# Transformer layer: cross-attention, gated expert feed-forward, norms, in split-precision matmuls

A Trainium2 kernel in raw Bass, and a series of changes to it. Each change is traced through the code, then its result is given.

The kernel runs four blocks of 512 tokens, and each block streams 82 weight units through two slots chosen by `u % 2`. For each unit the sync engine loads `w_st`, the scalar engine copies a rounded high half into `w_hi`, GPSIMD subtracts to form the low half in `w_lo`, and the tensor engine forms three products per chunk. The semaphores `w_loaded`, `w_hi_done` and `w_ready` order these stages, and `unit_used` holds a slot's rewrite until the tensor engine has used its old unit. `Count.at` turns a block index and an in-block count into a semaphore value, so each such semaphore must rise by exactly its declared count, times its step, for every block that another follows. Results leave eight PSUM banks under `full` and `read` semaphores.

## The inputs

The reference program's inputs, by name, type and shape:

~~~text
x: float32 [8, 256, 1024]
ctx_4096: float32 [8, 256, 1024]
g_xattn: float32 [1]
g_ffn: float32 [1]
L0_xattn_Wq: float32 [1536, 1024]
L0_xattn_Wk: float32 [384, 1024]
L0_xattn_Wv: float32 [384, 1024]
L0_xattn_Wo: float32 [1024, 1536]
L0_ffn_gate_w: float32 [1024, 8]
L0_ffn_up_w: float32 [1024, 2048]
L0_ffn_down_w: float32 [2048, 1024]
L0_ffn_fc1_w: float32 [1024, 512]
L0_ffn_fc2_w: float32 [512, 1024]
L0_ffn_expert_w: float32 [512, 512]
L0_ffn_ln_gamma: float32 [1024]
L0_ffn_ln_beta: float32 [1024]
~~~

## The kernel

This version passes the check below. Parts that the changes do not touch are left out, as marked.

~~~python
from contextlib import ExitStack
import concourse.bass as bass
from concourse import mybir
from concourse.alu_op_type import AluOpType as ALU
F32 = mybir.dt.float32
F32R = mybir.dt.float32r
ACT = mybir.ActivationFunctionType
AX = mybir.AxisListType
BATCH, SEQ, DIM = 8, 256, 1024
KV, GROUP, HD = 4, 4, 96
INT, LAT, EXPERTS = 2048, 512, 8
EPS = 1e-5
SCALE = float(HD) ** -0.5
P = 128
TOK = 512
BLOCKS = BATCH * SEQ // TOK
BPB = TOK // SEQ
TT = TOK // P
KC = DIM // P
HT = 3
OT = KV * HT
UT = INT // P
LT = LAT // P
HALF = DIM // 2
KVW = HT * P + KV * HD
GPAD = 66
DC = (LT + UT) // 2
MXW = TT * GROUP + P - GROUP
U_CTX = 0
U_Q00 = U_CTX + KC
U_X = U_Q00 + 1
U_Q = U_X + KC - 1
U_O = U_Q + KV * HT
U_FC1 = U_O + 2 * (OT // 2)
U_UP0 = U_FC1 + LT
U_EXP = U_UP0 + 2
U_UP2 = U_EXP + LT // 2
U_DOWN = U_UP2 + UT - 2
UNITS = U_DOWN + 2 * DC
assert UNITS % 2 == 0
UNIT_UP = [U_UP0, U_UP0 + 1] + [U_UP2 + j for j in range(UT - 2)]
EARLY = 4
PRING = 6
NBANK = 8
def steps_main():
    s = [("kv", 0, kc) for kc in range(KC)] + [("q", 0, 0)] + [("kv", 1, kc) for kc in range(KC)]
    s += [("q", 0, 1), ("max", 0, 0), ("max", 0, 1), ("q", 0, 2), ("max", 0, 2), ("max", 0, 3), ("q", 1, 0),
          ("maxT", 0), ("q", 1, 1)]
    for g in range(KV):
        n = g + 1
        if g == 0:
            order = [("max", n, 0), ("score", g, 0), ("q", n, 2), ("max", n, 1), ("score", g, 1), ("pv", g, 0),
                     ("max", n, 2), ("score", g, 2), ("pv", g, 1)]
        elif n < KV:
            order = [("max", n, 0), ("score", g, 0), ("q", n, 1), ("pv", g, 0), ("max", n, 1), ("score", g, 1),
                     ("q", n, 2), ("max", n, 2), ("score", g, 2), ("pv", g, 1)]
        else:
# ... lines 58 to 72 left out
STEPS = steps_main()
def riders():
    r = {("q", 0, 2): [(h, tt, 4 * h + tt) for h in (0, 1) for tt in range(TT)],
         ("q", 1, 0): [(2, tt, 1 + tt) for tt in range(TT)] + [(3, tt, 4 + tt) for tt in range(TT)]}
    r = {s: [(("max", 0, h, tt), at) for h, tt, at in v] for s, v in r.items()}
    r["q", 1, 1] = [(("maxT", 0), 2)]
    for g in range(KV - 1):
        for n in range(4):
            r["score", g, n] = [(("max", g + 1, n, tt), min(tt + 1, 3)) for tt in range(TT)]
    return r
RIDERS = riders()
# ... lines 84 to 125 left out
def t32_order(s):
    return s[1] if s[0] == "up" and s[1] < 2 else 2 + s[1] if s[0] == "exp" else LT + s[1]
def vector_steps():
    s = list(STEPS)
    for k in range(1, len(s)):
        if s[k][0] == "max" and (s[k - 1][0] == "pv" or s[k - 1] in (("q", 1, 1), ("q", 2, 2), ("q", 3, 2))):
            s[k - 1], s[k] = s[k], s[k - 1]
    s.remove(("pv", KV - 1, 3))
    s.insert(s.index(("o", 0, 1)) + 1, ("pv", KV - 1, 3))
    for n in range(1, KV):
        s.remove(("maxT", n))
        s.insert(s.index(("q", n + 1, 0) if n + 1 < KV else ("pv", n - 1, 2)), ("maxT", n))
    return s
LO_DVE = [k for k in range(KV * 16) if k in (1, 3, 5, 7) or k - (KV - 1) * 16 in (3, 7, 15)]
LO_POOL = [k for k in range(KV * 16 + LT + UT) if k not in LO_DVE]
VECTOR_STEPS = vector_steps()
BANK, FILLS = bank_plan()
MEAN_LINKS = 4
AHEAD_LINKS = 2 + 2 * (1 + MEAN_LINKS)
DVE_LINKS = 2 * KV * 4 + 4 * (1 + MEAN_LINKS) + TT + 2 + 3
FILLS_AHEAD = [1] * NBANK
assert NBANK == KC
def fill(block, job):
    b, k = BANK[job]
    if isinstance(block, str):
        return job[1], 1
    if isinstance(block, int) and block == BLOCKS - 1 and job[:2] == ("down", 1):
        k -= KC // 4
    return b, block * FILLS[b] + (FILLS_AHEAD[b] + k)
# ... lines 155 to 185 left out
def split_plan():
    plan = {}
    for k, s in enumerate(STEPS):
        u = U_EXP + s[1] // 2 if s[0] == "exp" and s[1] % 2 else None if s[0] == "exp" else unit_of(s)
        if u is None or s[0] == "up":
            continue
        if s[0] == "q":
            follows = next(x for x in STEPS[k + 1:] if x[0] not in ("max", "maxT"))
            s = follows if follows[0] == "score" else s
        plan.setdefault(s, []).append(u + 2)
    return plan
SPLITS = split_plan()
ENDS = unit_ends()
COUNTED = [u for u in range(UNITS) if u not in ENDS]
class Count:
    def __init__(self, sem, per, credit=0, step=1):
        self.sem, self.per, self.credit, self.step = sem, per, credit, step
    def at(self, block, k):
        return block * (self.per * self.step) + (self.credit + k * self.step)
def layer_kernel(nc, x, ctxT, g_x, g_f, w_kv, w_q, w_o, w_fc1, w_exp, w_up, w_down, w_gate, gamma, beta, out):
    ctx = ExitStack()
    with ctx:
        sem = lambda name: ctx.enter_context(nc.semaphore(name))
        base = (nc.sbuf_base + 31) // 32 * 32
        top = [base]
        def region(size):
            at = top[0]
            top[0] += (size + 31) // 32 * 32
            return at
        def place(name, shape, dtype, at):
            return nc.alloc_sbuf_tensor_at(name, shape, dtype, offset=at)
# ... lines 217 to 278 left out
        rstd = place("rstd", [P, TT], F32, region(32))
        logits = place("logits", [P, TT, EXPERTS], F32, region(128))
        top8 = place("top8", [P, TT, EXPERTS], F32, region(128))
        r_sum = place("r_sum", [P, TT], F32, region(32))
        nmr = place("nmr", [P, TT], F32, region(32))
        tg = place("tg", [P, 2], F32, region(32))
        assert top[0] <= nc.sbuf_usable_end, top[0] - nc.sbuf_usable_end
        o_part = lambda hi, t: ((oe_hi if hi else oe_lo)[:, t, :] if t < EARLY else
                                (o_hi if hi else o_lo)[:, t - EARLY, :])
        q_hi, q_lo = [qb_hi, qa_hi], [qb_lo, qa_lo]
        bank = [ctx.enter_context(nc.psum_tensor(f"bank{b}", [P, TOK], F32)) for b in range(NBANK)]
        full = [sem(f"bank_full{b}") for b in range(NBANK)]
        read = [sem(f"bank_read{b}") for b in range(NBANK)]
        w_loaded = [Count(sem(f"w_loaded{s}"), UNITS // 2, step=16) for s in range(2)]
        w_hi_done = Count(sem("w_hi_done"), UNITS)
        w_ready = Count(sem("w_ready"), UNITS)
        w_used = Count(sem("w_used"), len(COUNTED))
        c_loaded = [Count(sem(f"c_loaded{s}"), KC // 2, step=16) for s in range(2)]
        c_hi_done = Count(sem("c_hi_done"), KC)
        c_ready = Count(sem("c_ready"), KC)
        x_loaded = [Count(sem(f"x_loaded{t}"), 1, step=16) for t in range(TT)]
        xn_ready = Count(sem("xn_ready"), TT)
        xn2_ready = Count(sem("xn2_ready"), TT - 1)
        xn2_last = Count(sem("xn2_last"), 1)
        ln2_scales = Count(sem("ln2_scales"), 2)
        x1_hi = Count(sem("x1_hi"), KC)
        x2_hi = Count(sem("x2_hi"), KC)
        kv_hi = Count(sem("kv_hi"), 2 * (HT + TT))
        ones_ready = Count(sem("ones_ready"), 2)
        q_hi_done = Count(sem("q_hi_done"), KV * HT)
        p_used = Count(sem("p_used"), KV * 4 * 3)
# ... lines 310 to 334 left out
        block = ctx.enter_context(nc.Block())
        def waited(eng):
            eng.sem_inc(waits_ended, 1)
        def over_blocks(eng, body):
            with eng.Fori(0, BLOCKS - 1) as i:
                body(i, False)
            body(BLOCKS - 1, True)
        def unit_dram(u):
            if u == U_Q00:
                return w_q[0], DIM
            if u <= U_Q:
                return w_kv[u - U_CTX if u < U_Q00 else u - U_X], KVW
            if u < U_O:
                return w_q[u - U_Q], DIM
            if u < U_FC1:
                return w_o[u - U_O], DIM
            if u < U_UP0:
                return w_fc1[u - U_FC1], DIM
            if U_EXP <= u < U_UP2:
                return w_exp[u - U_EXP], DIM
            if u < U_DOWN:
                return w_up[UNIT_UP.index(u)], DIM
            return w_down[u - U_DOWN], DIM
        def unit_used(eng, i, u):
            if u in ENDS:
                b, v = fill(i, ENDS[u])
                eng.wait_ge(full[b], v)
            else:
                eng.wait_ge(w_used.sem, w_used.at(i, COUNTED.index(u) + 1))
        def lo_done(eng, i, k):
            done, tiles = (lo_ready_dve, LO_DVE) if k in LO_DVE else (lo_ready, LO_POOL)
            eng.wait_ge(done.sem, done.at(i, tiles.index(k) + 1))
        def late_tiles(c):
            return range(2 * c + 2, min(2 * c + 4, OT)) if c else ()
        def may_split(u, last):
            return u < UNITS or not last
        @block.sync
        def _(sp):
            def load_unit(i, u, ahead=None):
                src, n = unit_dram(u)
                if ahead is None:
                    sp.wait_ge(w_ready.sem, w_ready.at(i, u + 1 - 2))
                sp.dma_start(w_st[:, u % 2, 0:n], src).then_inc(w_loaded[u % 2].sem, 16)
            def load_ctx(i, kc):
                if kc >= 2:
                    sp.wait_ge(c_ready.sem, c_ready.at(i, kc + 1 - 2))
                    waited(sp)
                sp.dma_start(c_st[:, kc % 2, :], ctxT[i, kc]).then_inc(c_loaded[kc % 2].sem, 16)
            def load_rows(i):
                for tt in range(TT):
                    sp.dma_start(rows[:, tt, :], x_rows[i, tt]).then_inc(x_loaded[tt].sem, 16)
            sp.dma_start(rows[:, 0, :], x_rows[0, 0]).then_inc(x_loaded[0].sem, 16)
            sp.dma_start(tg[:, 0:1], g_x.partition_broadcast(P)).then_inc(small_loaded, 16)
            sp.dma_start(tg[:, 1:2], g_f.partition_broadcast(P)).then_inc(small_loaded, 16)
            sp.dma_start(gate_st[:, :, :], w_gate).then_inc(small_loaded, 16)
            for tt in range(1, TT):
                sp.dma_start(rows[:, tt, :], x_rows[0, tt]).then_inc(x_loaded[tt].sem, 16)
            load_ctx(0, 0)
            load_unit(0, 0, ahead=True)
            load_ctx(0, 1)
            load_unit(0, 1, ahead=True)
            HEAD = KC
# ... lines 397 to 399 left out
            def store(i, tt):
                sp.wait_ge(y_ready.sem, y_ready.at(i, tt + 1))
                waited(sp)
                sp.dma_start(out_rows[i, tt], y[:, tt, :]).then_inc(out_stored.sem, 16)
            def body(i, last):
                for u in range(HEAD, UNITS):
                    load_unit(i, u)
                    if U_O + 2 <= u < U_O + 2 + TT:
                        tt = u - (U_O + 2)
                        b, v = fill(i, ("pv", KV - 1, 3))
                        sp.wait_ge(full[b], v)
                        waited(sp)
                        sp.dma_start(x2[:, tt, :], x_rows[i, tt]).then_inc(xres_loaded[tt].sem, 16)
                    if u == U_FC1 - 2:
                        sp.wait_ge(o_ready.sem, o_ready.at(i, OT - EARLY))
                        sp.dma_start(gam[:, :], gamma.partition_broadcast(P)).then_inc(gb_loaded.sem, 16)
                        sp.dma_start(bet[:, :], beta.partition_broadcast(P)).then_inc(gb_loaded.sem, 16)
                    if u == U_DOWN - 4 and not last:
                        b, v = fill(i, ("exp", LT - 1))
                        sp.wait_ge(read[b], v + 1)
                        waited(sp)
                        load_rows(i + 1)
                if not last:
                    unit_used(sp, i, UNITS - 4)
                    waited(sp)
                    for u in range(HEAD):
                        load_ctx(i + 1, u)
# ... lines 427 to 429 left out
                else:
                    for tt in range(TT):
                        store(i, tt)
                    sp.wait_ge(out_stored.sem, out_stored.at(i, TT))
            over_blocks(sp, body)
        @block.scalar
        def _(act):
            copy = lambda o, i_: nc.scalar.activation(o, i_, ACT.Copy)
            def split_w(i, u, ahead=None):
                n = unit_dram(u % UNITS)[1]
                if ahead is None:
                    unit_used(act, i, u - 2)
                i, u = (i, u) if u < UNITS else (i + 1, u - UNITS)
                act.wait_ge(w_loaded[u % 2].sem, w_loaded[u % 2].at(i, u // 2 + 1))
                copy(w_hi[:, u % 2, 0:n], w_st[:, u % 2, 0:n]).then_inc(w_hi_done.sem, 1)
            def split_c(i, kc):
                act.wait_ge(c_loaded[kc % 2].sem, c_loaded[kc % 2].at(i, kc // 2 + 1))
                if kc >= 2:
                    unit_used(act, i, U_CTX + kc - 2)
                copy(c_hi[:, kc % 2, :], c_st[:, kc % 2, :]).then_inc(c_hi_done.sem, 1)
            def when_full(i, job):
                b, v = fill(i, job)
                act.wait_ge(full[b], v)
                return b
            def prob_used(i, k):
                if k % 4 == 3:
                    when_full(i, ("pv", k // 16, k // 4 % 4))
                else:
                    act.wait_ge(p_used.sem, p_used.at(i, k // 4 * 3 + k % 4 + 1))
            def guess_rstd(i, k, tt=slice(0, TT)):
                act.wait_ge(var_ready.sem, var_ready.at(i, k))
                nc.scalar.activation(rstd0[:, tt], var[:, tt], ACT.Ln).then_inc(lnvar_done.sem, 1)
                act.wait_ge(lnvar_done.sem, lnvar_done.at(i, k))
                nc.scalar.activation(rstd0[:, tt], rstd0[:, tt], ACT.Exp, scale=-0.5).then_inc(rstd_guess.sem, 1)
            def layernorm2(tt):
                nc.scalar.activation(rows[:, tt, :], x2[:, tt, :], ACT.Identity, bias=nmr[:, tt:tt + 1],
                                     scale=rstd[:, tt:tt + 1]).then_inc(xn2_ready.sem, 1)
# ... lines 467 to 479 left out
            def body(i, last):
                for s in STEPS:
# ... lines 482 to 552 left out
                        n = t32_order(s)
                        b = when_full(i, s)
                        if kind == "up":
                            lo_done(act, i, KV * 16 + n - 2)
                            nc.scalar.activation(t32[:, n % 2, :], bank[b][:, :], ACT.Relu).then_inc(relu_done.sem, 1)
                        if kind == "up" and may_split(u + 2, last):
                            split_w(i, u + 2)
                        b, v = fill(i, s)
                        act.wait_ge(read[b], v + 1)
                        dst = moe_hi[:, s[1], :] if kind == "exp" else h_hi[:, s[1], :]
                        copy(dst, t32[:, n % 2, :]).then_inc(t_hi_done.sem, 1)
                    elif kind == "down" and s[2] == DC - 1:
                        for tt in range(TT):
                            b = when_full(i, ("down", s[1], tt))
                            copy(y[:, tt, s[1] * HALF:(s[1] + 1) * HALF], bank[b][:, :]).then_inc(read[b], 1)
                            if s[1] == 1 and last:
                                guess_rstd(i, 3 + tt, slice(tt, tt + 1))
                    if kind == "o" and s[1:] == (1, OT // 2 - 2):
                        guess_rstd(i, 1, slice(0, 2))
                        act.wait_ge(ln2_scales.sem, ln2_scales.at(i, 1))
                        act.wait_ge(o_ready.sem, o_ready.at(i, OT - EARLY))
                        for tt in range(2):
                            layernorm2(tt)
                    if kind == "o" and s[1:] == (1, OT // 2 - 1):
                        guess_rstd(i, 2, slice(2, 4))
                        act.wait_ge(ln2_scales.sem, ln2_scales.at(i, 2))
                        layernorm2(2)
                    for v in SPLITS.get(s, ()):
                        if may_split(v, last):
                            split_w(i, v)
                    if kind == "kv" and s[1] == 0 and s[2] + 2 < KC:
                        split_c(i, s[2] + 2)
                    if kind == "down" and s[1] == 1 and s[2] >= DC - 2 and not last:
                        split_c(i + 1, s[2] - (DC - 2))
                    if kind == "down" and s[1:] == (0, 1) and not last:
                        guess_rstd(i, 3)
                    if kind == "down" and s[1:] == (1, DC - 1) and not last:
                        guess_rstd(i, 4)
            over_blocks(act, body)
        @block.gpsimd
        def _(pool):
            def lo(out_, x32, hi):
                return nc.gpsimd.tensor_tensor(out_, x32, hi.bitcast(F32), ALU.subtract)
            def split_w(i, u):
                i, u = (i, u) if u < UNITS else (i + 1, u - UNITS)
                n = unit_dram(u)[1]
                pool.wait_ge(w_hi_done.sem, w_hi_done.at(i, u + 1))
                lo(w_lo[:, u % 2, 0:n], w_st[:, u % 2, 0:n], w_hi[:, u % 2, 0:n]).then_inc(w_ready.sem, 1)
            def split_c(i, kc):
                pool.wait_ge(c_hi_done.sem, c_hi_done.at(i, kc + 1))
                lo(c_lo[:, kc % 2, :], c_st[:, kc % 2, :], c_hi[:, kc % 2, :]).then_inc(c_ready.sem, 1)
            pool.sem_inc(out_stored.sem, out_stored.credit)
            for b in range(NBANK):
                pool.sem_inc(read[b], 1)
            nc.gpsimd.memset(ident[:, :], 0.0).then_inc(zeroed, 1)
            nc.gpsimd.memset(gate_w[:, :, :].bitcast(F32), 0.0).then_inc(zeroed, 1)
            pool.wait_ge(zeroed, 2)
            nc.gpsimd.affine_select(out=ident[:, :], in_=ident[:, :], compare_op=ALU.not_equal, fill=1.0, base=0,
                                    pattern=[[-1, P]], channel_multiplier=1).then_inc(ident_ready, 1)
            pool.wait_ge(gate_hi_done, 1)
            lo(gate_w[:, :, 32:32 + EXPERTS], gate_st[:, :, :], gate_w[:, :, 0:EXPERTS]).then_inc(gate_ready, 1)
            for n in range(2):
                split_c(0, n)
                split_w(0, n)
            def body(i, last):
                for s in STEPS:
                    kind, u = s[0], unit_of(s)
# ... lines 620 to 636 left out
                    elif s == ("pv", KV - 2, 2):
                        for t in range(EARLY):
                            pool.wait_ge(o_hi_done.sem, o_hi_done.at(i, t + 1))
                            lo(o_part(False, t), o32[:, t, :], o_part(True, t)).then_inc(oe_ready.sem, 1)
                    elif kind == "gate":
                        b, v = fill(i, ("ln2T", KC - 1))
# ... lines 643 to 645 left out
                    elif kind in ("exp", "up"):
                        n = t32_order(s)
                        pool.wait_ge(t_hi_done.sem, t_hi_done.at(i, n + 1))
                        hi, dst = (moe_hi, moe_lo) if kind == "exp" else (h_hi, h_lo)
                        lo(dst[:, s[1], :], t32[:, n % 2, :], hi[:, s[1], :]).then_inc(lo_ready.sem, 1)
                    for v in SPLITS.get(s, ()):
                        if may_split(v, last):
# ... lines 653 to 659 left out
        def _(dve):
            v_ = nc.vector
            links = [0]
            def link(i, op):
                links[0] += 1
                op.then_inc(dve_chain.sem, 1)
                dve.wait_ge(dve_chain.sem, AHEAD_LINKS + dve_chain.at(i, links[0]) if i is not None else links[0])
            def when_full(i, job):
                b, v = fill(i, job)
                dve.wait_ge(full[b], v)
                return b
            def stats(src, tt, h):
                return v_.bn_stats(bn[:, tt, h, :], src[:, tt, h * HALF:(h + 1) * HALF])
            def variance(i, tiles):
                waited(dve)
                for tt in tiles:
                    op = v_.bn_aggr(mv[:, tt, :], bn[:, tt, :, :].rearrange("p a b -> p (a b)"))
                link(i, op)
                t = slice(tiles[0], tiles[-1] + 1)
                v_.tensor_scalar(var[:, t], mv[:, t, 1], EPS, None, ALU.add).then_inc(var_ready.sem, 1)
            def refine(i, ki, k, tiles):
                t = slice(tiles[0], tiles[-1] + 1)
                dve.wait_ge(rstd_guess.sem, rstd_guess.at(ki, k))
                link(i, v_.tensor_tensor(newt[:, t], rstd0[:, t], rstd0[:, t], ALU.mult))
                link(i, v_.scalar_tensor_tensor(newt[:, t], newt[:, t], -0.5, var[:, t], ALU.mult, ALU.mult))
                link(i, v_.scalar_tensor_tensor(rstd[:, t], newt[:, t], 1.5, rstd0[:, t], ALU.add, ALU.mult))
            def mean_var(i, ki, k):
                variance(i, range(TT))
                refine(i, ki, k, range(TT))
            def layernorm(dst, src, tt):
                return v_.tensor_scalar(dst[:, tt, :], src[:, tt, :], mv[:, tt, 0:1], rstd[:, tt:tt + 1],
                                        ALU.subtract, ALU.mult)
            def lo(out_, x32, hi):
                return v_.tensor_tensor(out_, x32, hi.bitcast(F32), ALU.subtract)
            def finish(i, tt):
                link(i, v_.scalar_tensor_tensor(y[:, tt, :], y[:, tt, :], mv[:, tt, 0:1], gam[:, :],
                                                ALU.subtract, ALU.mult))
                v_.scalar_tensor_tensor(y[:, tt, :], y[:, tt, :], rstd[:, tt:tt + 1], x2[:, tt, :],
                                        ALU.mult, ALU.add).then_inc(y_ready.sem, 1)
# ... lines 699 to 717 left out
            def body(i, last):
                links[0] = 0
                for s in VECTOR_STEPS:
                    kind = s[0]
                    if kind == "kv" and s[2] == KC - 1:
# ... lines 723 to 734 left out
                        for tt in range(TT):
                            b = when_full(i, ("kv", src, HT + tt))
                            dve.wait_ge(kv_hi.sem, kv_hi.at(i, src * (HT + TT) + HT + tt + 1))
                            lo(v_lo[:, src, tt, :, :], bank[b][:, 0:KV * HD].rearrange("p (g d) -> p g d", g=KV),
                               v_hi[:, src, tt, :, 0:HD]).then_inc(read[b], 1)
                    elif kind == "q":
                        g, t = s[1:]
                        b = when_full(i, s)
                        dve.wait_ge(q_hi_done.sem, q_hi_done.at(i, g * HT + t + 1))
                        lo(q_lo[g % 2][0:96, t, :], bank[b][0:96, :], q_hi[g % 2][0:96, t, :])
                        lo(q_lo[g % 2][32 * t:32 * t + 32, 3, :], bank[b][96:128, :],
                           q_hi[g % 2][32 * t:32 * t + 32, 3, :]).then_inc(read[b], 1)
                    elif kind == "max":
                        g, h = s[1:]
                        if h == 0 and g:
                            b, v = fill(i, ("maxT", g - 1))
                            dve.wait_ge(full[b], v)
                        for tt in range(TT):
                            b = when_full(i, s + (tt,))
# ... lines 754 to 762 left out
                    elif kind == "pv":
# ... lines 764 to 766 left out
                        acc = bank[b][:, :].rearrange("p (h s) -> p h s", h=2)
                        dve.wait_ge(inv_ready.sem, inv_ready.at(i, g * 4 + n + 1))
                        r = slice(32 * (n % 2), 32 * (n % 2) + 32)
                        guess, inv = inv_guess[r], neg_inv[r]
# ... lines 771 to 784 left out
                    elif kind == "score":
                        for kt in range(4):
                            k = s[1] * 16 + s[2] * 4 + kt
                            if k in LO_DVE:
                                b, v = fill(i, s + (kt,))
                                dve.wait_ge(read[b], v + 1)
                                lo(p_lo[:, k % PRING].rearrange("p b s -> p (b s)"), t32[:, k % 2, :],
                                   p_hi[:, k % PRING].rearrange("p b s -> p (b s)")).then_inc(lo_ready_dve.sem, 1)
                    elif kind == "o" and s[1] == 0 and s[2] < OT // 2 - 1:
                        for t in late_tiles(s[2]):
                            dve.wait_ge(o_hi_done.sem, o_hi_done.at(i, t + 1))
                            lo(o_part(False, t), o32[:, t, :], o_part(True, t)).then_inc(o_ready.sem, 1)
                    elif kind == "o" and s[2] == OT // 2 - 1:
                        half = s[1]
                        for tt in range(TT):
                            b = when_full(i, ("o", half, tt))
                            xs = x2[:, tt, half * HALF:(half + 1) * HALF]
                            if half == 0:
                                dve.wait_ge(xres_loaded[tt].sem, xres_loaded[tt].at(i, 1))
                            op = v_.scalar_tensor_tensor(xs, bank[b][:, :], tg[:, 0:1], xs, ALU.mult, ALU.add)
                            op.then_inc(read[b], 1)
                            b, v = fill(i, ("o", half, tt))
                            dve.wait_ge(read[b], v + 1)
                            op = stats(x2, tt, half)
                            if half == 1 and tt % 2:
                                link(i, op)
                                variance(i, [tt - 1, tt])
                                refine(i, i, 1 + tt // 2, [tt - 1, tt])
                                t = slice(tt - 1, tt + 1)
                                v_.scalar_tensor_tensor(nmr[:, t], mv[:, t, 0], -1.0, rstd[:, t], ALU.mult,
                                                        ALU.mult).then_inc(ln2_scales.sem, 1)
                        if half == 1:
                            layernorm(rows, x2, TT - 1).then_inc(xn2_last.sem, 1)
                    elif kind == "ln2T":
                        b = when_full(i, s)
                        dve.wait_ge(x2_hi.sem, x2_hi.at(i, s[1] + 1))
                        lo(x_lo[:, s[1], :], bank[b][:, :], x_hi[:, s[1], :]).then_inc(read[b], 1)
                    elif kind == "gateT":
                        b = when_full(i, s)
                        t4 = bank[b][:, :].rearrange("p (t e) -> p t e", t=TT)
                        link(i, v_.tensor_copy(logits[:, :, :], t4[:, :, 0:EXPERTS]))
                        v_.tensor_tensor(logits[:, :, :], logits[:, :, :], t4[:, :, 32:32 + EXPERTS],
                                         ALU.add).then_inc(read[b], 1)
                        b, v = fill(i, s)
                        dve.wait_ge(read[b], v + 1)
                        waited(dve)
                        for tt in range(TT):
                            op = v_.max(top8[:, tt, :], logits[:, tt, :])
                        link(i, op)
# ... lines 834 to 838 left out
                    elif kind == "fc1":
                        b = when_full(i, s)
                        dve.wait_ge(lat_hi_done.sem, lat_hi_done.at(i, s[1] + 1))
                        lo(lat_lo[:, s[1], :], bank[b][:, :], lat_hi[:, s[1], :]).then_inc(read[b], 1)
                    elif kind == "exp":
                        n = t32_order(s)
                        b, v = fill(i, ("rbc",))
                        dve.wait_ge(read[b], v + 1)
                        b = when_full(i, s)
                        lo_done(dve, i, KV * 16 + n - 2)
                        v_.tensor_tensor(t32[:, n % 2, :], bank[b][:, :], r_bc[:, :], ALU.mult).then_inc(read[b], 1)
                    elif kind == "up":
                        n = t32_order(s)
                        b = when_full(i, s)
                        dve.wait_ge(relu_done.sem, relu_done.at(i, s[1] + 1))
                        v_.scalar_tensor_tensor(t32[:, n % 2, :], bank[b][:, :], 0.0, t32[:, n % 2, :],
                                                ALU.max, ALU.mult).then_inc(read[b], 1)
                    elif kind == "down" and s[1:] == (0, 0) and not last:
                        for tt in range(TT):
                            dve.wait_ge(x_loaded[tt].sem, x_loaded[tt].at(i + 1, 1))
                            stats(rows, tt, 0)
                            op = stats(rows, tt, 1)
# ... lines 861 to 864 left out
                    elif kind == "ln1T" and not last:
                        b = when_full(i, s)
                        dve.wait_ge(x1_hi.sem, x1_hi.at(i + 1, s[1] + 1))
                        lo(x_lo[:, s[1], :], bank[b][:, :], x_hi[:, s[1], :]).then_inc(read[b], 1)
                    elif kind == "down" and s[2] == DC - 1:
                        for tt in range(TT):
                            b, v = fill(i, ("down", s[1], tt))
                            dve.wait_ge(read[b], v + 1)
                            op = stats(y, tt, s[1])
                            if s[1] == 1 and last:
# ... lines 875 to 884 left out
                    if kind == "down" and s[1:] == (0, 2):
                        dve.wait_ge(gb_loaded.sem, gb_loaded.at(i, 2))
                        v_.tensor_scalar(bet[:, :], bet[:, :], tg[:, 1:2], None, ALU.mult)
                        link(i, v_.tensor_scalar(gam[:, :], gam[:, :], tg[:, 1:2], None, ALU.mult))
# ... lines 889 to 896 left out
        def _(pe):
            mm = nc.tensor.matmul
            def split_product(out_, w, wl, m, ml, first, final):
                mm(out_, w, m, start=first, stop=False)
                mm(out_, w, ml, start=False, stop=False)
                return mm(out_, wl, m, start=False, stop=final)
            def when_free(i, job):
                b, v = fill(i, job)
                pe.wait_ge(read[b], v)
                return b
            def when_read(i, job):
                b, v = fill(i, job)
                pe.wait_ge(read[b], v + 1)
            def maximum_tile(i, job):
                g, h, tt = job[1:]
                if tt == 0:
                    pe.wait_ge(q_hi_done.sem, q_hi_done.at(i, g * HT + min(h, HT - 1) + 1))
                if job[1:] == (0, 0, 0):
                    pe.wait_ge(kv_hi.sem, kv_hi.at(i, (HT + TT) + HT))
                b = when_free(i, job)
                mm(bank[b][:, :], q_hi[g % 2][0:HD, h, tt * P:(tt + 1) * P],
                   k_hi[0:HD, g, tt // 2, :, :].rearrange("p c s -> p (c s)"),
                   start=True, stop=True).then_inc(full[b], 1)
            def transpose_maxima(i, job):
                when_read(i, ("max", job[1], GROUP - 1, TT - 1))
                b = when_free(i, job)
                for tt in range(TT):
                    op = nc.tensor.transpose(bank[b][:, tt * P:(tt + 1) * P],
                                             row_max[:, tt * GROUP:tt * GROUP + P], ident[:, :])
                op.then_inc(full[b], 1)
            def ride(i, s, at):
                for job, k in RIDERS.get(s, ()):
                    if k == at:
                        (maximum_tile if job[0] == "max" else transpose_maxima)(i, job)
            def transpose_tile(i, job, tt):
                kc = job[1]
                b = when_free(i, job) if tt == 0 else fill(i, job)[0]
                op = nc.tensor.transpose(bank[b][:, tt * P:(tt + 1) * P], rows[:, tt, kc * P:(kc + 1) * P],
                                         ident[:, :])
                if tt == TT - 1:
                    op.then_inc(full[b], 1)
            def transpose_rows(i, job, kc):
                b = when_free(i, job)
                for tt in range(TT):
                    op = nc.tensor.transpose(bank[b][:, tt * P:(tt + 1) * P], rows[:, tt, kc * P:(kc + 1) * P],
                                             ident[:, :])
                op.then_inc(full[b], 1)
            pe.wait_ge(ident_ready, 1)
            for tt in range(TT):
                pe.wait_ge(xn_ready.sem, tt + 1)
                for kc in range(KC):
                    transpose_tile("ahead", ("ln1T", kc), tt)
            pe.wait_ge(gate_ready, 1)
            def body(i, last):
                for s in STEPS:
                    kind, u = s[0], unit_of(s)
                    if kind == "exp":
                        u = U_EXP + s[1] // 2
                    units = {"o": OT // 2, "down": DC}.get(kind)
                    joined = units and s[1] == 1 and s[2] >= units - 2 and (kind == "o" or last)
                    if joined and s[2] == units - 2 or s == ("fc1", 0):
                        continue
                    if kind == "gate":
                        u = U_FC1
                    if u is not None:
                        if not joined:
                            pe.wait_ge(w_ready.sem, w_ready.at(i, u + 1))
                        wh, wl = w_hi[:, u % 2, :], w_lo[:, u % 2, :]
                    op = None
                    if kind == "kv":
                        src, kc = s[1:]
                        if src == 0:
                            pe.wait_ge(c_ready.sem, c_ready.at(i, kc + 1))
                            ah, al = c_hi[:, kc % 2, :], c_lo[:, kc % 2, :]
                        else:
                            ah, al = x_hi[:, kc, :], x_lo[:, kc, :]
                            if kc == 0:
                                b, _ = BANK[("ln1T", KC - 1)]
                                pe.wait_ge(read[b], i * FILLS[b] + (FILLS_AHEAD[b] + 1))
                        first, final = kc == 0, kc == KC - 1
                        for t in range(HT):
                            job = ("kv", src, t)
# ... lines 979 to 1011 left out
                    elif kind == "score":
                        g, n = s[1:]
                        bt, pair = n // 2, n % 2
                        if n == 0:
                            pe.wait_ge(ones_ready.sem, ones_ready.at(i, 1))
                            when_read(i, ("maxT", g))
                        heads, tok = slice(2 * pair, 2 * pair + 2), slice(bt * SEQ, (bt + 1) * SEQ)
                        A = HD + GROUP
# ... lines 1020 to 1043 left out
                    elif kind in ("o", "down"):
# ... lines 1045 to 1057 left out
                        if half == 0:
                            if kind == "down":
                                lo_done(pe, i, KV * 16 + t32_order(("exp", t) if t < LT else ("up", t - LT)))
                            elif t < EARLY:
                                pe.wait_ge(oe_ready.sem, oe_ready.at(i, t + 1))
                            else:
                                pe.wait_ge(o_ready.sem, o_ready.at(i, t - EARLY + 1))
                        order = [(tt, parts) for tt in range(TT)]
                        if joined:
                            p0, p1 = parts[:2], parts[2:]
                            order = [(0, p0), (1, p0), (0, p1), (1, p1), (2, parts), (3, parts)]
                        for tt, some in order:
                            job, tok = (kind, half, tt), slice(tt * P, (tt + 1) * P)
                            b = when_free(i, job) if c == 0 else fill(i, job)[0]
                            if joined and tt == 0:
                                pe.wait_ge(w_ready.sem, w_ready.at(i, u + (some is p1)))
                            for t, ah, al, wh, wl in some:
                                op = split_product(bank[b][:, :], ah[:, tok], al[:, tok], wh, wl,
                                                   t == 0, t == n_chunks - 1)
                                if t == n_chunks - 3 and joined and tt == TT - 1:
                                    op.then_inc(w_used.sem, 1)
                            if t == n_chunks - 1:
                                op.then_inc(full[b], 1)
                    elif kind == "ln2T":
                        for tt in range(TT if s[1] == 0 else 0):
                            if tt < TT - 1:
                                pe.wait_ge(xn2_ready.sem, xn2_ready.at(i, tt + 1))
                            else:
                                pe.wait_ge(xn2_last.sem, xn2_last.at(i, 1))
                            for kc in range(KC):
                                transpose_tile(i, ("ln2T", kc), tt)
                    elif kind == "ln1T" and not last:
                        if s[1] == 0:
                            pe.wait_ge(xn_ready.sem, xn_ready.at(i + 1, TT))
                        transpose_rows(i, s, s[1])
                    elif kind == "gate":
                        f = ("fc1", 0)
                        bg, bf = fill(i, s)[0], fill(i, f)[0]
                        for kc in range(KC):
                            c, g_w = slice(kc * P, (kc + 1) * P), gate_w[:, kc, :]
                            first, final = kc == 0, kc == KC - 1
                            pe.wait_ge(x2_hi.sem, x2_hi.at(i, kc + 1))
                            if first:
                                when_free(i, s)
# ... lines 1102 to 1119 left out
                    elif kind == "rbc":
                        pe.wait_ge(ones_ready.sem, ones_ready.at(i, 2))
                        pe.wait_ge(diag_ready.sem, diag_ready.at(i, 1))
                        b = when_free(i, s)
                        mm(bank[b][:, :], gate_ones[:, :], r_diag[:, :], start=True, stop=True).then_inc(full[b], 1)
# ... lines 1125 to 1127 left out
def kernel(x, ctx_4096, g_xattn, g_ffn, L0_xattn_Wq, L0_xattn_Wk, L0_xattn_Wv, L0_xattn_Wo, L0_ffn_gate_w,
# ... lines 1129 to 1137 left out
    def stationary(w, chunks, tiles=1):
        n = w.shape[1] // (P * tiles)
        return w.reshape(chunks, P, n, tiles, P).transpose(2, 1, 3, 0, 4).reshape(n, P, tiles * chunks * P)
    def moving(w):
        n = w.shape[0] // (2 * P)
        return w.reshape(n, 2, P, 2, HALF).transpose(3, 0, 2, 1, 4).reshape(2 * n, P, DIM)
# ... lines 1144 to 1159 left out
    args = [nc.dram_tensor(k, a.shape, F32, kind="ExternalInput").ap() for k, a in arrays.items()]
    args.append(nc.dram_tensor("out", (BATCH * SEQ, DIM), F32, kind="ExternalOutput").ap())
# ... lines 1162 to 1165 left out
~~~

## The check

Each version is built for the chip and then run in the instruction-level simulator with its race detector on. The run must end, and the outputs must be finite and agree with the reference within bounds. A version can fail by a data race (a PSUM bank conflict among them), a semaphore race, a deadlock, NaN or inf, wrong values, a read of memory that it has not written, or a refusal by the build. The simulator fills memory that was never written with NaN and refuses most reads of bytes that still belong to an earlier tile.

## Change 1, to the kernel above

~~~diff
--- before.py
+++ after.py
@@ -39,6 +39,7 @@
 UNITS = U_DOWN + 2 * DC
 assert UNITS % 2 == 0
 UNIT_UP = [U_UP0, U_UP0 + 1] + [U_UP2 + j for j in range(UT - 2)]
+U_LO_DVE = U_FC1 - 1
 EARLY = 4
 PRING = 6
 NBANK = 8
@@ -291,7 +292,8 @@
         read = [sem(f"bank_read{b}") for b in range(NBANK)]
         w_loaded = [Count(sem(f"w_loaded{s}"), UNITS // 2, step=16) for s in range(2)]
         w_hi_done = Count(sem("w_hi_done"), UNITS)
-        w_ready = Count(sem("w_ready"), UNITS)
+        w_ready = Count(sem("w_ready"), UNITS - 1)
+        w_ready_dve = Count(sem("w_ready_dve"), 1)
         w_used = Count(sem("w_used"), len(COUNTED))
         c_loaded = [Count(sem(f"c_loaded{s}"), KC // 2, step=16) for s in range(2)]
         c_hi_done = Count(sem("c_hi_done"), KC)
@@ -366,6 +368,11 @@
             eng.wait_ge(done.sem, done.at(i, tiles.index(k) + 1))
         def late_tiles(c):
             return range(2 * c + 2, min(2 * c + 4, OT)) if c else ()
+        def unit_split(eng, i, u):
+            if u == U_LO_DVE:
+                eng.wait_ge(w_ready_dve.sem, w_ready_dve.at(i, 1))
+            else:
+                eng.wait_ge(w_ready.sem, w_ready.at(i, u + 1 - (u > U_LO_DVE)))
         def may_split(u, last):
             return u < UNITS or not last
         @block.sync
@@ -373,7 +380,7 @@
             def load_unit(i, u, ahead=None):
                 src, n = unit_dram(u)
                 if ahead is None:
-                    sp.wait_ge(w_ready.sem, w_ready.at(i, u + 1 - 2))
+                    unit_split(sp, i, u - 2)
                 sp.dma_start(w_st[:, u % 2, 0:n], src).then_inc(w_loaded[u % 2].sem, 16)
             def load_ctx(i, kc):
                 if kc >= 2:
@@ -565,6 +572,8 @@
                         for tt in range(TT):
                             b = when_full(i, ("down", s[1], tt))
                             copy(y[:, tt, s[1] * HALF:(s[1] + 1) * HALF], bank[b][:, :]).then_inc(read[b], 1)
+                            if s[1] == 1 and not last and tt == TT - 2:
+                                split_w(i, u + 2)
                             if s[1] == 1 and last:
                                 guess_rstd(i, 3 + tt, slice(tt, tt + 1))
                     if kind == "o" and s[1:] == (1, OT // 2 - 2):
@@ -578,7 +587,7 @@
                         act.wait_ge(ln2_scales.sem, ln2_scales.at(i, 2))
                         layernorm2(2)
                     for v in SPLITS.get(s, ()):
-                        if may_split(v, last):
+                        if may_split(v, last) and v != UNITS + 1:
                             split_w(i, v)
                     if kind == "kv" and s[1] == 0 and s[2] + 2 < KC:
                         split_c(i, s[2] + 2)
@@ -594,6 +603,8 @@
             def lo(out_, x32, hi):
                 return nc.gpsimd.tensor_tensor(out_, x32, hi.bitcast(F32), ALU.subtract)
             def split_w(i, u):
+                if u == U_LO_DVE:
+                    return
                 i, u = (i, u) if u < UNITS else (i + 1, u - UNITS)
                 n = unit_dram(u)[1]
                 pool.wait_ge(w_hi_done.sem, w_hi_done.at(i, u + 1))
@@ -815,6 +826,10 @@
                                                         ALU.mult).then_inc(ln2_scales.sem, 1)
                         if half == 1:
                             layernorm(rows, x2, TT - 1).then_inc(xn2_last.sem, 1)
+                    elif kind == "o" and U_LO_DVE in SPLITS[s]:
+                        k = U_LO_DVE % 2
+                        dve.wait_ge(w_hi_done.sem, w_hi_done.at(i, U_LO_DVE + 1))
+                        lo(w_lo[:, k, :], w_st[:, k, :], w_hi[:, k, :]).then_inc(w_ready_dve.sem, 1)
                     elif kind == "ln2T":
                         b = when_full(i, s)
                         dve.wait_ge(x2_hi.sem, x2_hi.at(i, s[1] + 1))
@@ -960,7 +975,7 @@
                         u = U_FC1
                     if u is not None:
                         if not joined:
-                            pe.wait_ge(w_ready.sem, w_ready.at(i, u + 1))
+                            unit_split(pe, i, u)
                         wh, wl = w_hi[:, u % 2, :], w_lo[:, u % 2, :]
                     op = None
                     if kind == "kv":
@@ -1070,7 +1085,7 @@
                             job, tok = (kind, half, tt), slice(tt * P, (tt + 1) * P)
                             b = when_free(i, job) if c == 0 else fill(i, job)[0]
                             if joined and tt == 0:
-                                pe.wait_ge(w_ready.sem, w_ready.at(i, u + (some is p1)))
+                                unit_split(pe, i, u - (some is p0))
                             for t, ah, al, wh, wl in some:
                                 op = split_product(bank[b][:, :], ah[:, tok], al[:, tok], wh, wl,
                                                    t == 0, t == n_chunks - 1)
~~~

The low half of weight unit `U_LO_DVE` moves from GPSIMD to the vector engine under a new semaphore `w_ready_dve`, and the scalar engine splits unit `UNITS + 1` earlier, between `y` copies. Two things are to be checked: whether every `unit_split` wait covers the residual of the unit it names, and whether the earlier `split_w` can finish its waits before the last `y` copy.

`U_LO_DVE` is 39, the last "o" unit, in slot 1. GPSIMD returns for it, so `w_ready` rises 81 times a block, and for u > 39 the awaited `u + 1 - (u > U_LO_DVE)` = u counts units 0 to 38 and 40 to u. From the next block, unit -2 gives 81(i + 1) - 1, unit 80's count. The vector engine waits for `w_hi_done.at(i, U_LO_DVE + 1)`, which follows the use of unit 37, so its `w_lo` slot is free. In the joined step `u - (some is p0)` names 38 for `p0` and 39 for `p1`. Each wait covers its own unit.

The early call has u = 81 and splits unit 83, unit 1 of the next block. `unit_used` for unit 81 needs tensor engine products of `("down", 1, 9)`; there `when_free` runs only for `c == 0`, so no `y` copy of this step is needed. `load_unit` for unit 1 awaits the split of unit 81, already issued by the scalar engine under unit 79's step. Skipping `UNITS + 1` in the loop leaves one split.

Verdict: it passes the check.

Result: the version passed the check.

## Change 2, on top of change 1

~~~diff
--- before.py
+++ after.py
@@ -587,7 +587,7 @@
                         act.wait_ge(ln2_scales.sem, ln2_scales.at(i, 2))
                         layernorm2(2)
                     for v in SPLITS.get(s, ()):
-                        if may_split(v, last) and v != UNITS + 1:
+                        if may_split(v, last):
                             split_w(i, v)
                     if kind == "kv" and s[1] == 0 and s[2] + 2 < KC:
                         split_c(i, s[2] + 2)
~~~

The scalar engine's loop over `SPLITS` no longer skips `UNITS + 1`, while the call `split_w(i, u + 2)` between the `y` copies stays. Two things are to be checked: whether the rewrite of any `w_hi` slot is ordered after the reads of its earlier contents, and whether `w_hi_done` advances by `UNITS` for each block's units.

The call between the `y` copies has u = 81, so it writes unit 83, unit 1 of block i + 1, into `w_hi[:, 1, 0:768]` after `unit_used(act, i, 81)`. That wait orders it after the tensor engine's reads of unit 81. Now the loop reaches v = 83 in the same step, and `may_split` is true in every block but the last. The second call waits for `unit_used` of unit 81 again and for the same `w_loaded[1]` value, both already met.

Only the fourth `y` copy lies between the two calls, and it waits on `full[b]` from the tensor engine. No wait makes the second write follow the completion of the first, nor GPSIMD's read of what the first stored. The two scalar engine writes of slot 1 are unordered.

`w_hi_done` then rises 83 times for 82 units, so in block 1 GPSIMD's wait for unit 2, at 82 + 3 = 85, is met before unit 2 is copied. That second fault needs the next block's unit 2, whereas the unordered rewrite occurs before it.

Verdict: it fails with a data race.

Result: the version failed with a data race.

~~~text
RaceCondition: Single-core race (core 0)
WRITE(w_hi_86) without proper synchronization with prior op WRITE(w_hi_86) which is Activation instruction #397, but this WRITE is only synchronized with Activation instructions through #391.
Prior Instruction I-2437 : ACT Activation wait:S[w_loaded1]>=R[Activation_tmp_2413] out=[dt.float32r@w_hi_86_set+1024:[[2048, 128], [1, 768]]] in=[dt.float32@w_st_85_set+1024:[[2048, 128], [1, 768]], 0, 1, 0] func=ActivationFunctionType.Copy  update:S[w_hi_done]++1
Current Instruction I-2442 : ACT Activation wait:S[w_loaded1]>=R[Activation_tmp_2413] out=[dt.float32r@w_hi_86_set+1024:[[2048, 128], [1, 768]]] in=[dt.float32@w_st_85_set+1024:[[2048, 128], [1, 768]], 0, 1, 0] func=ActivationFunctionType.Copy  update:S[w_hi_done]++1
~~~

## Change 3, on top of change 1

~~~diff
--- before.py
+++ after.py
@@ -380,7 +380,7 @@
             def load_unit(i, u, ahead=None):
                 src, n = unit_dram(u)
                 if ahead is None:
-                    unit_split(sp, i, u - 2)
+                    sp.wait_ge(w_ready.sem, w_ready.at(i, u + 1 - 2))
                 sp.dma_start(w_st[:, u % 2, 0:n], src).then_inc(w_loaded[u % 2].sem, 16)
             def load_ctx(i, kc):
                 if kc >= 2:
~~~

In `load_unit` the sync engine waits on `w_ready` at the plain unit index instead of calling `unit_split` for unit `u - 2`. Two things are to be checked: whether each `w_ready` value awaited can be reached without the load that waits for it, and whether the load of unit `U_LO_DVE + 2` into `w_st` follows the vector engine's read of that slot.

GPSIMD skips unit 39, so k increments of `w_ready` with k above 39 mean all units up to k except 39. For u up to 40 the awaited u - 1 still names unit u - 2. For u from 41 to 81 it names unit u - 1: load 41 awaits 40 increments, which include unit 40's. The split of unit u - 1 needs its own load and the tensor engine's use of unit u - 3, never load u. For the next block, units 0 and 1 await 81(i + 1) - 1 and 81(i + 1), which units 80 and 81 supply. Every value is reachable.

Load 41 overwrites `w_st[:, 1]`, which the vector engine reads for unit 39. Unit 40's split follows the scalar engine's copy, which waits on `unit_used(act, i, 38)`. In the joined step `w_used` rises only at tt = 3 and `full` only after `p1` products, both behind `unit_split` for unit 39 at `(0, p1)`. That wait is on `w_ready_dve`, raised by the vector engine's subtraction. Its read of the slot is finished before load 41 is issued.

Verdict: it passes the check.

Result: the version passed the check.
